# A change to a kernel

A Trainium2 kernel in raw Bass. Each change is traced through the code before it is run; then its result is given, and at the end why.

## The inputs

From the reference program:

~~~python
kernel_name = 'mk_decoder_preln_d2_seqx_r8_8f3ab1'
~~~

The reference program's inputs, by name, type and shape:

~~~text
x: float32 [32, 128, 128]
ctx_1024: float32 [32, 77, 128]
L0_attn_W_attn: float32 [128, 384]
L0_attn_b_attn: float32 [384]
L0_attn_W_proj: float32 [128, 128]
L0_attn_b_proj: float32 [128]
L0_xattn_ln1_w: float32 [128]
L0_xattn_ln1_b: float32 [128]
L0_xattn_ln2_w: float32 [128]
L0_xattn_ln2_b: float32 [128]
L0_xattn_Wq: float32 [128, 1024]
L0_xattn_Wkv: float32 [128, 2048]
L0_xattn_Wo: float32 [1024, 128]
L0_ffn_w_gate: float32 [384, 128]
L0_ffn_w_up: float32 [384, 128]
L0_ffn_w_down: float32 [128, 384]
L1_attn_w_qkv: float32 [384, 128]
L1_attn_w_out: float32 [128, 128]
L1_attn_b_out: float32 [128]
L1_xattn_Wq: float32 [128, 128]
L1_xattn_bq: float32 [128]
L1_xattn_Wkv: float32 [128, 256]
L1_xattn_bkv: float32 [256]
L1_xattn_Wproj: float32 [128, 128]
L1_xattn_bproj: float32 [128]
L1_ffn_gate_w: float32 [64, 128]
L1_ffn_gate_bias: float32 [64]
L1_ffn_eg_w: float32 [64, 64, 128]
L1_ffn_eu_w: float32 [64, 64, 128]
L1_ffn_ed_w: float32 [64, 128, 64]
L1_ffn_sg_w: float32 [128, 128]
L1_ffn_su_w: float32 [128, 128]
L1_ffn_sd_w: float32 [128, 128]
~~~

## The kernel

This version passes the check below. Parts that the changes do not touch are left out, as marked.

~~~python
from contextlib import ExitStack
import concourse.bass as bass
import numpy as np
from concourse import mybir
F32 = mybir.dt.float32
BF16 = mybir.dt.bfloat16
F32R = mybir.dt.float32r
I16 = mybir.dt.int16
U16 = mybir.dt.uint16
ALU = mybir.AluOpType
ACT = mybir.ActivationFunctionType
AX = mybir.AxisListType
B, T, C, L = 32, 128, 128, 77
H, D = 16, 8
HC, NC = 4, 4
# ... lines 16 to 18 left out
MASKED = -1e30
class Names:
    pass
def wait(engine, semaphore, value):
    if isinstance(semaphore, Count):
        semaphore, value = semaphore.semaphore, value + semaphore.before
    if not isinstance(value, int) or value > 0:
        engine.wait_ge(semaphore, value)
# ... lines 27 to 38 left out
        self.keys, self.cross, self.first_value, self.split_weights = keys, cross, first_value, split_weights
# ... lines 40 to 68 left out
        self.semaphore, self.before = semaphore, before
# ... lines 70 to 86 left out
        self.packed = count("packed", 48 * B)
# ... lines 88 to 91 left out
        self.scores = count("scores", NC * B)
# ... lines 93 to 95 left out
        self.scores_t = count("scores_t", NC * B)
# ... lines 97 to 107 left out
        self.measured = count("measured", B)
SLOTS = 4
RING = 3
FIRST, SECOND = slice(0, B // 2), slice(B // 2, B)
EARLY, REST = slice(0, 8), slice(8, B)
# ... lines 113 to 132 left out
def attention_tensor(pe, nc, m, a, tail=None, in_gap=None):
# ... lines 134 to 166 left out
    def scores(a, b, u, c):
# ... lines 168 to 174 left out
        nc.tensor.matmul(bank.rearrange("p (h k) -> p h k", h=HC), a.queries(b, c)[0:DATA], a.keys_of_heads(b, c)[0:DATA],
                         start=a.mask is None, stop=True)\
            .then_inc(s.scores.semaphore, 1)
# ... lines 178 to 183 left out
    def scores_t(a, b, u, c):
# ... lines 185 to 192 left out
        last.then_inc(s.scores_t.semaphore, 1)
# ... lines 194 to 213 left out
    def project_out(a, b):
        wait(pe, a.s.heads_s, b + 1)
        nc.tensor.matmul(m.back[:, 128:256], m.ot[:], a.wo, start=True, stop=True).then_inc(a.s.projected_out.semaphore, 1)
    def body(b, u):
        before, front = place(a, b - 1), place(a, b - u % 2 + a.ahead)
# ... lines 219 to 266 left out
    def run():
        front(4, 0, 0)
        for b in range(2):
            for c in range(NC):
                scores(a, b, b, c)
            wait(pe, a.s.max_s, b)
            transpose_maxima(a, b, 6)
        front(6, 1, 2)
        scores(a, 2, 2, 0)
        scores_t(a, 0, 0, 0)
        over_sequences(body)
    if a.earlier is None and a.paired:
        return opening, run
    if a.earlier is None:
# ... lines 281 to 293 left out
        scores(a, 2, 2, 0)
        pe.wait_ge(m.s.sloped, 16 * SLOTS + 16)
        scores_t(a, 0, 0, 0)
    over_sequences(body)
    if a.later is None:
# ... lines 299 to 307 stand in the diff
        wait(act, a.s.transposed, q + 2)
        wait(act, a.s.valued, q)
        if a.cross:
            nc.scalar.copy(m.ct[:, 0:2 * a.columns].rearrange("p (k t) -> p k t", k=2),
                           m.asked[:, 0:256].rearrange("p (k t) -> p k t", k=2)[:, :, 0:a.columns])
        nc.scalar.copy(m.xt[:], m.front[:, 0:256]).then_inc(a.s.inputs_t.semaphore, 2)
    def query(a, q, high):
# ... lines 315 to 317 left out
        else:
            wait(act, a.s.keyed, q + 2)
            wait(act, a.s.packed, 48 * q)
# ... lines 321 to 332 left out
    def exponentials(a, b, c):
        s, j = a.s, NC * b + c
        wait(act, s.scores_t, j + 1)
        wait(act, s.weighted, j - NC + 1)
        nc.scalar.activation(m.pt[0:a.keys, c, :, :].rearrange("p h t -> p (h t)"), m.flip[c % 2][0:a.keys, :],
                             ACT.Exp).then_inc(s.exped.semaphore, 1)
    def copy_sums(a, b):
        wait(act, a.s.weighted, NC * b + NC)
        wait(act, a.s.sums_t, b)
        nc.scalar.copy(m.ys[:], m.mixed[:]).then_inc(a.s.sums_s.semaphore, 1)
    def copy_heads(a, b):
# ... lines 344 to 346 left out
        nc.scalar.activation(m.ot[:], m.back[:, 0:128], ACT.Identity, bias=extra, scale=1.0).then_inc(a.s.heads_s.semaphore, 1)
    def body(b, u):
        before, front = place(a, b - 1), place(a, b - u % 2 + a.ahead)
# ... lines 350 to 378 left out
        root_scalar(act, nc, m, m.s, 10, at=EARLY)
# ... lines 380 to 384 left out
        root_scalar(act, nc, m, m.s, 11, at=REST)
# ... lines 386 to 409 left out
def attention_vector(dve, nc, m, a, link, rest_statistics=None, rest_norms=None, tail=None, in_gap=None):
    def normalise(a, q):
        wait(dve, a.s.transposed, q)
        for k in range(2):
            last = nc.vector.tensor_scalar(m.xn[:, k, :], tok(m.x, q + k), one(m.rstd, q + k), one(m.shift, q + k),
                                           ALU.mult, ALU.add)
        last.then_inc(a.s.normed.semaphore, 2)
# ... lines 417 to 422 left out
    def maxima(a, b, c):
        s, j = a.s, NC * b + c
        wait(dve, s.scores, j + 1)
# ... lines 426 to 430 left out
    def heads_out(a, b):
# ... lines 432 to 435 left out
        nc.vector.reciprocal(m.rs[:].unsqueeze(2), sums[:, :, SUM:SUM + 1]).then_inc(s.recips.semaphore, 1)
        wait(dve, s.recips, b + 1)
        nc.vector.tensor_tensor(m.o[:].rearrange("p (h d) -> p h d", d=D), sums[:, :, 0:D],
                                m.rs[:].unsqueeze(2).broadcast_to([128, H, D]), ALU.mult).then_inc(s.heads_out.semaphore, 1)
    def update(a, b):
        wait(dve, a.s.projected_out, b + 1)
        wait(dve, a.s.based, b + 1)
        nc.vector.tensor_tensor(tok(m.x, b), m.back[:, 128:256], tok(m.x, b), ALU.add)\
            .then_inc(a.s.updated.semaphore, 1)
    def statistics(a, b):
        wait(dve, a.s.updated, b + 1)
        nc.vector.bn_stats(m.stats[:, b, :] if isinstance(b, int) else
                           m.stats[:, bass.ds(b, 1), :].rearrange("p a k -> p (a k)"), tok(m.x, b))\
            .then_inc(a.s.measured.semaphore, 1)
# ... lines 450 to 454 left out
    def body(b, u):
        for c in range(NC):
# ... lines 457 to 463 left out
            if c == 1 and a.later is not None and isinstance(b, int) and b == B - a.ahead - 4:
                wait(dve, a.s.measured, B // 2)
# ... lines 466 to 468 left out
            if c == 1 and a.earlier is not None and isinstance(b, int) and b == 1:
                wait(dve, a.earlier.s.measured, B)
# ... lines 471 to 485 left out
    def opening(n):
        if n == 2:
            dve.wait_ge(m.fs.measured, 8)
# ... lines 489 to 496 left out
    def run():
        dve.wait_ge(m.fs.measured, B)
        variances(nc, m, m.s, link, m.stats, at=REST)
# ... lines 500 to 503 left out
        norms(nc, m, m.s, link, 11, m.stats, m.rstd, m.shift, at=REST)
# ... lines 505 to 534 left out
    if a.later is None:
# ... lines 536 to 542 left out
        wait(dve, a.s.measured, B)
def attention_pool(pool, nc, m, a, fill_later=None, tail=None):
# ... lines 545 to 599 left out
def attention_sync(sp, m, a, load_context=None, load_experts=None, load_more=None):
    def save(a, places, v):
        for src, rows, part in places:
            view = src[:] if src in (m.q_lo, m.k_lo) else src[:].bitcast(F32)
            sp.dma_start(rows[v, :, PART * part:PART * part + PART].rearrange("j r c t -> (r c) j t"),
                         view[:, 0:rows.shape[-1]]).then_inc(a.s.packed.semaphore, 16)
# ... lines 606 to 617 left out
    def load_rows(a, b):
        s, u, v = a.s, b % SLOTS, b // 2 % 2
        wait(sp, s.packed, 96 * (b // 2) + 96)
        wait(sp, s.scores_t, NC * (b - SLOTS) + NC)
        at = 128 * (b % 2)
# ... lines 623 to 627 left out
    def load_pair(a, p):
        s = a.s
        wait(sp, s.packed, 96 * p + 96)
        wait(sp, s.scores_t, NC * 2 * (p - RING + 1))
# ... lines 632 to 689 left out
    at = slice(k * 128, k * 128 + 128) if isinstance(k, int) else bass.ds(k * 128, 128)
# ... lines 691 to 707 left out
        self.scores = sem(f"{stage}_scores")
# ... lines 709 to 722 left out
        self.measured = sem(f"{stage}_measured")
# ... lines 724 to 736 left out
def wide_tensor(pe, nc, m, s, first):
# ... lines 738 to 749 left out
    def transpose_inputs(p, v, k, asked):
        pe.wait_ge(s.latents, 2 * p + 1)
        pe.wait_ge(s.contexts, 2 * p + 1)
        wait(pe, s.queries, asked)
        for part in range(2):
            last = nc.tensor.transpose(m.ask[:, 128 * part:128 * part + 128], m.kv[:, v, k, part, :], m.ident[:])
        last.then_inc(s.transposed, 1)
# ... lines 757 to 765 left out
    def scores(p, v, n):
# ... lines 767 to 777 left out
        for part in range(2):
# ... lines 779 to 790 left out
        for part in range(2):
# ... lines 792 to 805 left out
    def transpose_output(p, asked):
        pe.wait_ge(s.out_s, p + 1)
        wait(pe, s.queries, asked)
        for k in range(2):
            last = nc.tensor.transpose(m.ask[:, 128 * k:128 * k + 128], m.y[:, 128 * k:128 * k + 128], m.ident[:])
        last.then_inc(s.out_t, 1)
# ... lines 812 to 837 left out
    def tail(b, c):
# ... lines 839 to 856 left out
    def second_scores():
        scores(0, 0, 1)
    def run():
        pe.wait_ge(s.weight_lows, 8)
        pe.wait_ge(m.s.zeros, 6)
        over_pairs(body)
        weigh(PAIRS - 1, 1, STEPS - 1)
        project_out(PAIRS - 1, 1, XC - 1)
        transpose_output(PAIRS - 1, 0)
    return tail, second_scores, run
def wide_scalar(act, nc, m, s):
    def copy_inputs(p, v, k):
        act.wait_ge(s.transposed, 2 * p + k + 1)
        wait(act, s.scores, STEPS * (p - 1))
        nc.scalar.copy(m.kvt_hi[:, v, k, :], m.ask[:, 0:128])
        nc.scalar.copy(m.kvt[:, v, k, :], m.ask[:, 0:256]).then_inc(s.inputs_t, 1)
# ... lines 873 to 890 left out
    def copy_output(p):
        act.wait_ge(s.projected_out, XC * p + XC)
        wait(act, s.out_t, p)
        nc.scalar.copy(m.y[:], m.out[:, 0:256]).then_inc(s.out_s, 1)
# ... lines 895 to 917 left out
    def tail(b, c):
# ... lines 919 to 931 left out
    def first_exponentials(n):
        exponentials(0, 0, n)
    def run():
        over_pairs(body)
        copy_heads(PAIRS - 1, 1, XC - 1)
        copy_output(PAIRS - 1)
    return tail, first_exponentials, run
def wide_vector(dve, nc, m, s, first, link):
# ... lines 940 to 945 left out
    def normalise(p, i):
        k, b = i // 2, 2 * p + i // 2
        if i == 0:
            wait(dve, s.latents, 2 * p - 1)
            wait(dve, s.contexts, 2 * p - 1)
        if i % 2 == 0:
            last = nc.vector.tensor_scalar(m.xn[:, k, :], tok(m.x, b), one(m.rstd, b), one(m.shift, b), ALU.mult, ALU.add)
        else:
            last = nc.vector.tensor_scalar(m.cs[0:L, k, :], tok(m.ctx, b)[0:L], one(m.crstd, b, L),
                                           one(m.cshift, b, L), ALU.mult, ALU.add)
        last.then_inc(s.normed, 1)
# ... lines 957 to 981 left out
    def update(p):
        dve.wait_ge(s.out_t, p + 1)
        x = two(m.x, 2 * p)
        nc.vector.tensor_tensor(x, m.ask[:, 0:256], x, ALU.add).then_inc(s.updated, 1)
# ... lines 986 to 1041 left out
    def tail(b, c):
# ... lines 1043 to 1070 left out
    def run():
# ... lines 1072 to 1085 left out
def wide_pool(pool, nc, m, s, first):
# ... lines 1087 to 1096 left out
    def inputs(p, v, step):
# ... lines 1098 to 1115 left out
        else:
            pool.wait_ge(s.inputs_t, 2 * p + 2)
            nc.gpsimd.tensor_tensor(m.kvt_lo[:, v, :, :], m.kvt[:, v, :, 0:T], m.kvt_hi[:, v, :, :].bitcast(F32),
                                    ALU.subtract).then_inc(s.inputs_lo, 1)
# ... lines 1120 to 1125 left out
    def tail(b):
        if b == 27:
            wait(pool, first.packed, 48 * B)
            nc.gpsimd.memset(m.kv[:, :, :, 1, :], 0.0).then_inc(m.s.zeros, 1)
            pool.wait_ge(m.s.affine_in, 16 * 4)
        if b == 28:
            pool.wait_ge(m.s.zeros, 5)
            inputs(0, 0, 0)
        if b == 29:
            inputs(0, 0, 1)
        if b == 31:
            inputs(0, 0, 4)
    def run():
        wait(pool, first.scores_t, NC * B)
        inputs(0, 0, 2)
        inputs(0, 0, 3)
        wait(pool, first.weighted, NC * B)
        nc.gpsimd.memset(m.pw[:, :, :, KW:256], 0.0).then_inc(m.s.zeros, 1)
        probabilities(0, 0, 0)
        probabilities(0, 0, 1)
        over_pairs(body)
    return tail, run
FI, FT = 384, 3
GB = 4
G = B // GB
QW, QN = GB * T, G
QMAX, WQMAX, QBLOCK = 32767.0, 7.0, 32
MAGIC = 1.5 * 2.0 ** 23
class FeedForwardSemaphores:
    def __init__(self, sem, stage):
# ... lines 1156 to 1173 left out
        self.hidden = sem(f"{stage}_hidden")
        self.hidden_out = sem(f"{stage}_hidden_out")
        self.updated = sem(f"{stage}_updated")
        self.measured = sem(f"{stage}_measured")
(SX, IX, SU, FU, SG, FG, S2, F2, SO, FO) = range(10)
QUANTISE_STEPS = 16
def quantise_weights(dve, nc, m, n):
    w, at, count = (m.wug, 0, 2 * FT * C // QBLOCK) if n < 8 else (m.wdn, 24, FI // QBLOCK)
    flat, blocks = w[:], w[:].rearrange("p (n k) -> p n k", k=QBLOCK)
# ... lines 1183 to 1207 left out
def ffn_vector(dve, nc, m, s, link, opening):
# ... lines 1209 to 1222 left out
    def round_inputs(g):
# ... lines 1224 to 1231 left out
        nc.vector.tensor_scalar(rows, rows, col(IX), MAGIC, ALU.mult, ALU.add).then_inc(s.input_sums, 1)
# ... lines 1233 to 1252 left out
    def gated(n):
        dve.wait_ge(s.rounded_sigmoids, n + 1)
        nc.vector.tensor_tensor(block(m.gate, n), m.g16[:, n % 3, :], m.u16[:, n % 2, :], ALU.mult).then_inc(s.products, 1)
# ... lines 1256 to 1268 left out
    def hidden(n):
        dve.wait_ge(s.sums, n + 1)
        dve.wait_ge(s.ups, n + 1)
        nc.vector.scalar_tensor_tensor(block(m.gate, n), block(m.gate, n), MAGIC, block(m.up16, n),
                                       ALU.subtract, ALU.mult).then_inc(s.products, 1)
# ... lines 1274 to 1282 left out
    def round_hidden(n):
        dve.wait_ge(s.sums, G + n + 1)
        wait(dve, s.hidden_out, n - 1)
        nc.vector.tensor_scalar(m.sig[:, n % 2, :], block(m.gate, n), MAGIC, None, ALU.subtract).then_inc(s.hidden, 1)
    def update(n):
        dve.wait_ge(s.hidden_out, n + 1)
        x = block_x(m, n)
        nc.vector.scalar_tensor_tensor(x, m.bank[n % 4][:], col(SO), x, ALU.mult, ALU.add).then_inc(s.updated, 1)
    def statistics(n):
        dve.wait_ge(s.updated, n + 1)
        for b in range(GB * n, GB * n + GB):
            nc.vector.bn_stats(m.stats[:, b, :], tok(m.x, b)).then_inc(s.measured, 1)
# ... lines 1295 to 1305 left out
def ffn_scalar(act, nc, m, s):
    col = lambda k: m.scal[:, k:k + 1]
    def copy_inputs(g):
        act.wait_ge(s.transposed, g + 1)
        wait(act, s.projected, 2 * FT * (g - 1))
        nc.scalar.activation(m.rqt[:, g % 2, :], m.bank[6][:], ACT.Identity, bias=m.magic[:, 1:2]).then_inc(s.rounded_t, 1)
    def copies(g):
        for t in range(2 * FT):
            act.wait_ge(s.projected, 2 * FT * g + t + 1)
            at = g * BW + t % FT * QW
            nc.scalar.copy((m.up if t < FT else m.gate)[:, at:at + QW], m.bank[t][:]).then_inc(s.copied, 1)
            if t == 2 and g + 1 < G:
                copy_inputs(g + 1)
    def round_gate(n):
        wait(act, s.products, n - 2)
        nc.scalar.activation(m.g16[:, n % 3, :], block(m.gate, n), ACT.Identity, scale=col(FG)).then_inc(s.gates, 1)
    def sigmoid(n):
        act.wait_ge(s.gates, n + 1)
        wait(act, s.rounded_sigmoids, n - 1)
        nc.scalar.activation(m.sig[:, n % 2, :], m.g16[:, n % 3, :], ACT.Sigmoid, scale=col(SG)).then_inc(s.sigmoids, 1)
    def round_up(n):
        nc.scalar.activation(block(m.up16, n), block(m.up, n), ACT.Identity, scale=col(FU)).then_inc(s.ups, 1)
    def rounding_sum(n, k):
        nc.scalar.activation(block(m.gate, n), block(m.gate, n), ACT.Identity, bias=m.magic[:, 0:1], scale=col(k))\
# ... lines 1330 to 1366 left out
def ffn_tensor(pe, nc, m, s, opening):
# ... lines 1368 to 1375 left out
    def transpose_inputs(g):
        pe.wait_ge(s.input_sums, g + 1)
        wait(pe, s.rounded_t, g)
        for q in range(GB):
            last = nc.tensor.transpose(m.bank[6][:, q * 128:q * 128 + 128], m.rq[:, g % 2, q * 128:q * 128 + 128],
                                       m.ident[:])
        last.then_inc(s.transposed, 1)
# ... lines 1383 to 1395 left out
    def down(n):
        pe.wait_ge(s.hidden, n + 1)
# ... lines 1398 to 1412 left out
E, EK, EG, EGK = 64, 6, 8, 4
NT = E // 2 + 1
LAG = 3
SHARES = 4
class ExpertSemaphores:
    def __init__(self, sem, stage):
# ... lines 1419 to 1421 left out
        self.x_hi = sem(f"{stage}_x_hi")
        self.x_lo = sem(f"{stage}_x_lo")
        self.logits = sem(f"{stage}_logits")
        self.scores = sem(f"{stage}_scores")
# ... lines 1426 to 1430 left out
        self.share_in = [sem(f"{stage}_share_in{k}") for k in range(SHARES)]
# ... lines 1432 to 1440 left out
def moe_tensor(pe, nc, m, s):
    def transpose_inputs(g):
        pe.wait_ge(s.normed, g + 1)
        for q in range(GB):
            last = nc.tensor.transpose(m.misc[:, q * 128:q * 128 + 128], m.xg[:, q, :], m.ident[:])
        last.then_inc(s.x_t, 1)
    def logits(g):
        pe.wait_ge(s.x_f, g + 1)
        for q in range(GB):
            last = nc.tensor.matmul(m.misc[:, q * E:q * E + E], m.xf[:, q * 128:q * 128 + 128],
                                    m.gate_w[:], start=True, stop=True)
        last.then_inc(s.logits, 1)
    def transpose_shares(g):
        pe.wait_ge(m.s.route, ROUTE_STEPS * (g + 1))
        for q in range(GB // 2):
            last = nc.tensor.transpose(m.misc[:, q * 128:q * 128 + 128], m.w[:, q * 128:q * 128 + 128], m.ident[:])
        last.then_inc(s.shares_t, 1)
    def three(bank, w_hi, w_lo, x_hi, x_lo, first=True, last=True):
# ... lines 1459 to 1473 stand in the diff
    def project_down(g, k):
        n, tile = NT * g + k, slice(128 * k, 128 * k + 128)
        if k == 0:
            wait(pe, s.out_s, g)
        pe.wait_ge(s.los, n + 1)
        three(m.out_bank[:], m.w_hi[:, 2, tile], m.w_lo[:, 2, tile], m.h_hi[:, k % 3, :], m.h_lo[:, k % 3, :],
              first=k == 0, last=k == NT - 1).then_inc(s.downed, 1)
    def transpose_output(g):
        pe.wait_ge(s.out_s, g + 1)
        for q in range(GB):
            last = nc.tensor.transpose(m.misc[:, q * 128:q * 128 + 128], m.yt[:, q * 128:q * 128 + 128],
                                       m.ident[:])
        last.then_inc(s.out_t, 1)
# ... lines 1487 to 1493 stand in the diff
                project_down(g - 1, k - LAG + NT)
            if k == 5 and before:
# ... lines 1496 to 1498 left out
                transpose_inputs(g + 1)
            if k == 9 and after:
# ... lines 1501 to 1513 stand in the diff
    body(0, 0)
    body(1, 1)
    with engine.Fori(1, G // 2 - 1) as i:
        body(2 * i, 0)
        body(2 * i + 1, 1)
    body(G - 2, 0)
    body(G - 1, 1)
def moe_scalar(act, nc, m, s):
    def copy_inputs(g):
        act.wait_ge(s.x_t, g + 1)
        wait(act, s.x_lo, g)
        nc.scalar.copy(m.xf[:], m.misc[:]).then_inc(s.x_f, 1)
    def routing_scores(g):
        act.wait_ge(s.logits, g + 1)
        nc.scalar.activation(m.sg[:], m.misc[:, 0:GB * E], ACT.Sigmoid).then_inc(s.scores, 1)
    def copy_shares(g):
        act.wait_ge(s.shares_t, g + 1)
        wait(act, s.rows_saved, 32 * g)
        nc.scalar.copy(m.share_t[:], m.misc[:, 0:256]).then_inc(s.shares, 1)
# ... lines 1533 to 1538 left out
    def high_part(g, u, k):
        n = NT * g + k
        act.wait_ge(s.hiddens, n + 1)
        wait(act, s.downed, n - 2)
        nc.scalar.copy(m.h_hi[:, k % 3, :], m.h[:, (k + u) % 2, :]).then_inc(s.his, 1)
    def copy_output(g):
        act.wait_ge(s.downed, NT * (g + 1))
        nc.scalar.copy(m.yt[:], m.out_bank[:]).then_inc(s.out_s, 1)
    def body(g, u):
        before, after = group_exists(g - 1), group_exists(g + 1)
        for k in range(NT):
# ... lines 1550 to 1552 left out
            if k > 1:
                high_part(g, u, k - 2)
            elif before:
                high_part(g - 1, 1 - u, NT - 2 + k)
            if k == 7 and after:
                copy_inputs(g + 1)
            if k == 9 and after:
# ... lines 1560 to 1574 stand in the diff
            b = GB * g + q
            last = nc.vector.tensor_scalar(m.xg[:, q, :], tok(m.x, b), one(m.rstd, b), one(m.shift, b),
                                           ALU.mult, ALU.add)
# ... lines 1578 to 1584 stand in the diff
    def route(g, n):
        at = ROUTE_STEPS * g + n
        wait(dve, m.s.route, at)
        if n == 0:
            dve.wait_ge(s.scores, g + 1)
# ... lines 1590 to 1641 left out
        last.then_inc(m.s.route, 1)
# ... lines 1643 to 1649 left out
    def hidden(g, u, k):
        n = NT * g + k
        dve.wait_ge(s.products, n + 1)
        wait(dve, s.los, n - 1)
        here = (k + u) % 2
        if k < NT - 1:
            dve.wait_ge(s.share_in[k % SHARES], 16 * ((NT - 1) // SHARES * g + k // SHARES + 1))
            nc.vector.tensor_tensor(m.h[:, here, :], m.share_b[:, k % SHARES, :], m.h1[here][:], ALU.mult)\
                .then_inc(s.hiddens, 1)
        else:
            nc.vector.tensor_copy(m.h[:, here, :], m.h1[here][:]).then_inc(s.hiddens, 1)
    def update(g):
        dve.wait_ge(s.out_t, g + 1)
        for q in range(GB):
            x = tok(m.x, GB * g + q)
            nc.vector.tensor_tensor(x, m.misc[:, q * 128:q * 128 + 128], x, ALU.add)\
                .then_inc(s.updated, 1)
    def body(g, u):
        before, after = group_exists(g - 1), group_exists(g + 1)
        for k in range(NT):
# ... lines 1670 to 1674 left out
            if k == 2 and after:
                normalise(g + 1)
            if k == 6 and before:
                update(g - 1)
            if k == 8 and after:
# ... lines 1680 to 1697 stand in the diff
        pool.wait_ge(s.his, n + 1)
        nc.gpsimd.tensor_tensor(m.h_lo[:, k % 3, :], m.h[:, (k + u) % 2, :],
                                m.h_hi[:, k % 3, :].bitcast(F32), ALU.subtract).then_inc(s.los, 1)
    def body(g, u):
        for k in range(NT):
            if k > 0:
                low_part(g, u, k - 1)
            elif group_exists(g - 1):
# ... lines 1706 to 1715 stand in the diff
            sp.dma_start(m.share_rows[u].rearrange("e (p k t) -> k e p t", k=2, t=T)[k],
                         m.share_t[E * k:E * k + E, :]).then_inc(s.rows_saved, 16)
# ... lines 1718 to 1723 stand in the diff
    def store(g):
        sp.wait_ge(s.updated, GB * g + GB)
        first = g * GB if isinstance(g, int) else None
        dst = out[first:first + GB] if isinstance(g, int) else out[bass.ds(g * GB, GB)]
        src = x_view[:, first:first + GB, :] if isinstance(g, int) else x_view[:, bass.ds(g * GB, GB), :]
# ... lines 1729 to 1744 left out
def inverse_root(nc, m, s, link, n, value, out, p, at=slice(0, B)):
# ... lines 1746 to 1753 left out
def variances(nc, m, s, link, stats, p=128, at=slice(0, B)):
    st, t0, t1, var = stats[0:p, at], m.t0[0:p, at], m.t1[0:p, at], m.var[0:p, at]
    link(nc.vector.tensor_tensor(t0, st[:, :, 1], st[:, :, 4], ALU.subtract))
    link(nc.vector.tensor_tensor(t0, t0, t0, ALU.mult))
    link(nc.vector.tensor_tensor(t1, st[:, :, 2], st[:, :, 5], ALU.add))
    link(nc.vector.tensor_scalar(t1, t1, 1.0 / C, None, ALU.mult))
    link(nc.vector.scalar_tensor_tensor(var, t0, 0.25, t1, ALU.mult, ALU.add))
    nc.vector.tensor_scalar(m.vare[0:p, at], var, EPS, None, ALU.add).then_inc(s.to_root, 1)
def norms(nc, m, s, link, n, stats, rstd, shift, p=128, at=slice(0, B)):
    st, t0 = stats[0:p, at], m.t0[0:p, at]
    inverse_root(nc, m, s, link, n, m.vare[0:p, at], rstd[0:p, at], p, at)
    link(nc.vector.tensor_tensor(t0, st[:, :, 1], st[:, :, 4], ALU.add))
    link(nc.vector.scalar_tensor_tensor(shift[0:p, at], t0, -0.5, rstd[0:p, at], ALU.mult, ALU.mult))
def norm_vector(nc, m, s, link, n, stats, rstd, shift, p=128):
    variances(nc, m, s, link, stats, p)
    norms(nc, m, s, link, n, stats, rstd, shift, p)
def renorm_begin(nc, m, s, link, at):
    t0, rstd = m.t0[:, at], m.rstd[:, at]
    link(nc.vector.tensor_tensor(t0, rstd, rstd, ALU.mult))
    link(nc.vector.tensor_tensor(t0, t0, m.var[:, at], ALU.mult))
    nc.vector.tensor_scalar(m.vare[:, at], t0, EPS, None, ALU.add).then_inc(s.to_root, 1)
# ... lines 1775 to 1778 left out
def variance_step(nc, m, s, link, stats, p, at, i):
# ... lines 1780 to 1786 left out
    else:
        link(nc.vector.scalar_tensor_tensor(var, t0, 0.25, t1, ALU.mult, ALU.add))
        nc.vector.tensor_scalar(m.vare[0:p, at], var, EPS, None, ALU.add).then_inc(s.to_root, 1)
# ... lines 1790 to 1816 left out
def root_scalar(act, nc, m, s, n, p=128, at=slice(0, B)):
    act.wait_ge(s.to_root, n)
    nc.scalar.activation(m.root[0:p, at], m.vare[0:p, at], ACT.Sqrt).then_inc(s.rooted, 1)
def program(nc, io, out):
    arena = ExitStack()
    with arena:
        def sem(name):
            return arena.enter_context(nc.semaphore(name))
        def placer(stack):
            def sb(name, shape, dtype=F32):
                return stack.enter_context(nc.sbuf_tensor(name, shape, dtype))
            return sb
# ... lines 1829 to 1831 left out
        sb = placer(arena)
        m.x = sb("x", [128, B * C])
        m.stats = sb("stats", [128, B, 6])
        m.cstats = sb("cstats", [128, B, 6])
        m.rstd = sb("rstd", [128, B])
        m.shift = sb("shift", [128, B])
# ... lines 1838 to 1841 left out
        m.root = sb("root", [128, B])
# ... lines 1843 to 1850 left out
        m.c.root = sb("c_root", [128, B])
# ... lines 1852 to 1854 left out
        m.causal = sb("causal", [128, HC * T], BF16)
        m.xn = sb("xn", [128, 2, C])
        m.cs = sb("cs", [128, 4, C])
# ... lines 1858 to 1867 stand in the diff
        m.bases = sb("bases", [128, 3, C])
        m.cols = sb("cols", [128, 7])
        m.scal = sb("scal", [128, 10])
# ... lines 1871 to 1874 left out
        m.blocks = sb("blocks", [128, RING * H])
# ... lines 1876 to 1913 left out
        m.w_hi = sb("w_hi", [128, 3, NT * 128], F32R)
        m.w_lo = sb("w_lo", [128, 3, NT * 128], F32R)
        with ExitStack() as part:
            over = placer(part)
# ... lines 1918 to 1924 stand in the diff
        with ExitStack() as part:
            over = placer(part)
            m.g16 = over("g16", [128, 3, FT * QW], I16)
            m.u16 = over("u16", [128, 2, FT * QW], U16)
        m.score_hi = sb("score_hi", [128, XH, C], F32R)
        m.out_hi = sb("out_hi", [128, XH, C], F32R)
        with ExitStack() as part:
            over = placer(part)
# ... lines 1933 to 1947 stand in the diff
            m.kvt_hi = over("kvt_hi", [128, 2, 2, T], F32R)
            m.pw = over("pw", [128, 2, 2, 256])
            m.pwt_hi = over("pwt_hi", [128, 2, 512], F32R)
# ... lines 1951 to 1963 left out
            m.wug_t = over("wug_t", [128, 2 * FT * C])
            m.wdn_t = over("wdn_t", [128, FI])
        with ExitStack() as part:
# ... lines 1967 to 1995 stand in the diff
        m.k_lo = sb("k_lo", [128, 2 * T])
        m.xt = sb("xt", [128, 2 * T])
        m.ct = sb("ct", [128, 2 * T])
        m.vx = sb("vx", [128, 2, H, ROWS])
# ... lines 2000 to 2017 left out
        m.gate_bank, m.up_bank, m.h1, m.out_bank, m.misc = bank[0:2], bank[2:4], bank[4:6], bank[6], bank[7]
        m.s, m.es = Names(), Names()
# ... lines 2020 to 2029 left out
        m.s.stats = sem("all_stats")
# ... lines 2031 to 2035 left out
        m.s.route = sem("all_route")
        m.s.stored = sem("all_stored")
        m.es.split_hi, m.es.split = sem("experts_split_hi"), sem("experts_split")
        m.es.raw = [sem("experts_raw0"), sem("experts_raw1")]
        shared = {n: sem(f"attention_{n}") for n in AttentionSemaphores.NAMES}
        s0, s3, s4 = (AttentionSemaphores(shared, n) for n in range(3))
        s1, s2, s5 = WideSemaphores(sem, "wide"), FeedForwardSemaphores(sem, "ffn"), ExpertSemaphores(sem, "moe")
        m.fs = s2
        s4.copied = [sem("cross_copied0"), sem("cross_copied1")]
        col = lambda k: m.cols[:, k:k + 1]
        attn0 = Attention(
# ... lines 2047 to 2055 left out
        cross = Attention(
# ... lines 2057 to 2059 left out
        attn0.s, attn1.s, cross.s = s0, s3, s4
        attn1.later, cross.earlier = cross, attn1
# ... lines 2062 to 2093 left out
        with nc.Block() as block:
            @block.sync
            def _(sp):
                x_view = m.x[:].rearrange("t (b c) -> t b c", c=C)
# ... lines 2098 to 2122 left out
                def load_experts(k, u):
                    wait(sp, m.es.split, k - 1)
                    src = io["experts"][k] if isinstance(k, int) else io["experts"][bass.ds(k, 1)].rearrange("a p n c -> p (a n) c")
                    sp.dma_start(m.raw[:, u, :, :], src).then_inc(m.es.raw[u], 16)
# ... lines 2127 to 2133 left out
                def load_context(q):
                    v = q // 2 % 2
                    wait(sp, s4.transposed, q - 2)
                    sp.dma_start(m.cs[0:L, 2 * v:2 * v + 2, :], io["ctx_1024"][q:q + 2].rearrange("a t c -> t a c"))\
                        .then_inc(s4.copied[v], 16)
                sp.wait_ge(m.s.zeros, 9)
# ... lines 2140 to 2146 stand in the diff
                def fill(k_diag, u):
                    columns = k_diag.shape[-1]
                    return nc.gpsimd.tensor_copy(k_diag[:, u, :, :, :].rearrange("p h c t -> p (h c) t"),
                                                 m.blocks[:, 0:H].unsqueeze(2).broadcast_to([128, H, columns]))
# ... lines 2151 to 2167 left out
                tail, run_wide = wide_pool(pool, nc, m, s1, s0)
                attention_pool(pool, nc, m, attn0, tail=tail)
                run_wide()
                pool.wait_ge(m.s.wide_in, m.wide_loads)
                ffn_pool(pool, nc, m, s2)
                clear_values(7)
# ... lines 2174 to 2182 stand in the diff
                    nc.scalar.dma_start(dst, src).then_inc(m.s.weights, 16)
                act.wait_ge(m.s.weights, m.weights_in)
                for u in range(2):
                    last = nc.scalar.copy(m.k_diag0[:, u, :, :, :].rearrange("p h c t -> p (h c) t"),
                                          m.blocks[:, 0:H].unsqueeze(2).broadcast_to([128, H, T]))
# ... lines 2188 to 2190 left out
                tail, first_exponentials, run_wide = wide_scalar(act, nc, m, s1)
                attention_scalar(act, nc, m, attn0, lambda: root_scalar(act, nc, m, m.s, 2, at=slice(per, B)),
                                 tail, first_exponentials)
                run_wide()
# ... lines 2195 to 2203 stand in the diff
                def first_statistics(b):
                    nc.vector.bn_stats(m.stats[:, b, :], tok(m.x, b)).then_inc(m.s.stats, 1)
                def rest_statistics():
# ... lines 2207 to 2227 left out
                tail, first_maxima, run_wide = wide_vector(dve, nc, m, s1, s0, link)
                attention_vector(dve, nc, m, attn0, link, rest_statistics, rest_norms, tail, first_maxima)
                run_wide()
                norm_vector(nc, m, m.s, link, 9, m.stats, m.rstd, m.shift)
# ... lines 2232 to 2253 stand in the diff
    rel = (at[None, :] - at[:, None]).astype(np.float32)
    slope = 2.0 ** -np.arange(1, H + 1, dtype=np.float32)
    future = rel > 0
    hidden = np.where(future, np.float32(MASKED), np.float32(0))
    causal = np.repeat(hidden[:, None, :], HC, 1)
    alibi = at[None, :] * slope[:, None]
    alibi = np.where(future[:, None, :], np.float32(MASKED), alibi[None])
    blocks = np.zeros((128, RING, HC, NC), np.float32)
# ... lines 2262 to 2273 left out
def layouts(w):
    place = np.arange(C)
    order = 32 * (place // HC % NC) + D * (place % HC) + place // (NC * HC)
    def packed(a, parts):
# ... lines 2278 to 2281 left out
    def up(a, shared):
        pairs = a.reshape(E // 2, 2, 64, C).transpose(0, 2, 1, 3).reshape(E // 2, 128, C)
        return np.concatenate([pairs, shared[None]]).transpose(0, 2, 1)
# ... lines 2285 to 2314 left out
~~~

## The check

Each version is built for the chip and then run in the instruction-level simulator with its race detector on. The run must end, and the outputs must be finite and agree with the reference within bounds. A version can fail by a data race, a semaphore race, a deadlock, NaN or inf, wrong values, a read of memory that it has not written, or a refusal by the build. The simulator fills memory that was never written with NaN and refuses most reads of bytes that still belong to an earlier tile. The race detector takes semaphore waits and drains, with what follows from them, as order. Queue order serves between TensorE's matmuls and transposes, except in the row-tile case below; on another engine it does not order a compute instruction's write after an earlier compute instruction's read, whatever the distance. It also counts as data races, when nothing orders them, two engines on one PSUM bank and 32-partition quadrant, reads included; two matmuls from different row tiles of one tiling mode into one bank and quadrant; and two Pool instructions in which different Q7 cores both read or both write the same 16 partitions, the cores being counted from each operand's start partition. A wait on an engine's compute instruction covers its earlier compute instructions. Most reads of SBUF or PSUM bytes last written under another tensor's name are refused, padding included.

## Change 1, to the kernel above

~~~diff
--- before.py
+++ after.py
@@ -299,9 +299,13 @@
         weigh(a, B - 1, SLOTS - 1, 2)
         weigh(a, B - 1, SLOTS - 1, 3)
         if in_gap is not None:
-            in_gap()
+            in_gap(0)
         transpose_sums(a, B - 1)
+        if in_gap is not None:
+            in_gap(1)
         transpose_heads(a, B - 1)
+        if in_gap is not None:
+            in_gap(2)
         project_out(a, B - 1)
 def attention_scalar(act, nc, m, a, rest_roots=None, tail=None, in_gap=None):
     def copy_inputs(a, q):
@@ -1459,15 +1463,18 @@
         nc.tensor.matmul(bank, w_hi, x_hi, start=first, stop=False)
         nc.tensor.matmul(bank, w_hi, x_lo, start=False, stop=False)
         return nc.tensor.matmul(bank, w_lo, x_hi, start=False, stop=last)
-    def project(g, u, k):
+    def gate(g, u, k):
         n, tile = NT * g + k, slice(128 * k, 128 * k + 128)
         if k == 0:
             pe.wait_ge(s.x_hi, g + 1)
             pe.wait_ge(s.x_lo, g + 1)
         wait(pe, s.silus, n - 1)
-        x_hi, x_lo = m.x_hi[:, u, :], m.x_lo[:, u, :]
+        x_hi, x_lo = m.x_hi[u][:], m.x_lo[u][:]
         three(m.gate_bank[(k + u) % 2][:], m.w_hi[:, 0, tile], m.w_lo[:, 0, tile], x_hi, x_lo)\
             .then_inc(s.gated, 1)
+    def up(g, u, k):
+        n, tile = NT * g + k, slice(128 * k, 128 * k + 128)
+        x_hi, x_lo = m.x_hi[u][:], m.x_lo[u][:]
         wait(pe, s.products, n - 1)
         three(m.up_bank[(k + u) % 2][:], m.w_hi[:, 1, tile], m.w_lo[:, 1, tile], x_hi, x_lo)\
             .then_inc(s.upped, 1)
@@ -1487,7 +1494,9 @@
     def body(g, u):
         before, after = group_exists(g - 1), group_exists(g + 1)
         for k in range(NT):
-            project(g, u, k)
+            if not isinstance(g, int) or g > 0 or k > 1:
+                gate(g, u, k)
+                up(g, u, k)
             if k >= LAG:
                 project_down(g, k - LAG)
             elif before:
@@ -1501,13 +1510,29 @@
                 logits(g + 1)
             if k == 28 and after:
                 transpose_shares(g + 1)
-    transpose_inputs(0)
-    logits(0)
-    transpose_shares(0)
-    over_groups(pe, body)
-    for k in range(NT - LAG, NT):
-        project_down(G - 1, k)
-    transpose_output(G - 1)
+    def tail(b, c):
+        if (b, c) == (27, 0):
+            transpose_inputs(0)
+        if (b, c) == (28, 0):
+            logits(0)
+        if (b, c) == (31, 1):
+            transpose_shares(0)
+    def gap(n):
+        if n == 0:
+            pe.wait_ge(m.es.split, 2)
+            gate(0, 0, 0)
+        elif n == 1:
+            up(0, 0, 0)
+        else:
+            gate(0, 0, 1)
+    def run():
+        up(0, 0, 1)
+        pe.wait_ge(m.es.split, B + 1)
+        over_groups(pe, body)
+        for k in range(NT - LAG, NT):
+            project_down(G - 1, k)
+        transpose_output(G - 1)
+    return tail, gap, run
 def group_exists(g):
     return not isinstance(g, int) or 0 <= g < G
 def over_groups(engine, body):
@@ -1560,15 +1585,31 @@
                 routing_scores(g + 1)
             if k == 28 and after:
                 copy_shares(g + 1)
-    copy_inputs(0)
-    routing_scores(0)
-    copy_shares(0)
-    over_groups(act, body)
-    high_part(G - 1, 1, NT - 2)
-    high_part(G - 1, 1, NT - 1)
-    copy_output(G - 1)
+            if k == 6 and isinstance(g, int) and g == 0:
+                root_scalar(act, nc, m, m.s, 15, at=REST)
+    def first_exponentials():
+        act.wait_ge(s.logits, 1)
+        nc.scalar.activation(m.sg[:], m.misc[:, 0:GB * E], ACT.Exp, scale=-1.0).then_inc(s.scores, 1)
+    def tail(b, c):
+        if (b, c) == (25, 2):
+            root_scalar(act, nc, m, m.s, 14, at=EARLY)
+        if (b, c) == (27, 1):
+            copy_inputs(0)
+        if (b, c) == (28, 1):
+            first_exponentials()
+        if (b, c) == (31, 2):
+            copy_shares(0)
+    def gap(n):
+        if n == 0:
+            nc.scalar.activation(m.c.root[:, 0:H], m.blocks[:, 0:H], ACT.Silu)
+    def run():
+        over_groups(act, body)
+        high_part(G - 1, 1, NT - 2)
+        high_part(G - 1, 1, NT - 1)
+        copy_output(G - 1)
+    return tail, gap, run
 ROUTE_STEPS = 16
-def moe_vector(dve, nc, m, s):
+def moe_vector(dve, nc, m, s, cross, link):
     def normalise(g):
         wait(dve, s.x_t, g)
         for q in range(GB):
@@ -1578,7 +1619,7 @@
         last.then_inc(s.normed, 1)
     def split_inputs(g, u):
         dve.wait_ge(s.x_f, g + 1)
-        nc.vector.tensor_copy(m.x_hi[:, u, :], m.xf[:]).then_inc(s.x_hi, 1)
+        nc.vector.tensor_copy(m.x_hi[u][:], m.xf[:]).then_inc(s.x_hi, 1)
     rows = lambda t, n: t[:].rearrange("p (q n) -> p q n", n=n)
     def wide(t, n):
         return t.unsqueeze(2).broadcast_to([128, GB, n])
@@ -1680,18 +1721,39 @@
                 split_inputs(g + 1, 1 - u)
             if 11 <= k < 11 + ROUTE_STEPS and after:
                 route(g + 1, k - 11)
-    normalise(0)
-    split_inputs(0, 0)
-    for n in range(ROUTE_STEPS):
-        route(0, n)
-    over_groups(dve, body)
-    hidden(G - 1, 1, NT - 1)
-    update(G - 1)
+            if k == 10 and isinstance(g, int) and g == 0:
+                norms(nc, m, m.s, link, 15, m.stats, m.rstd, m.shift, at=REST)
+    def first_scores():
+        dve.wait_ge(s.scores, 1)
+        link(nc.vector.tensor_scalar(m.sg[:], m.sg[:], 1.0, None, ALU.add))
+        link(nc.vector.reciprocal(m.sg[:], m.sg[:]))
+    def tail(b, c):
+        if (b, c) == (24, 0):
+            wait(dve, cross.measured, 8)
+            variances(nc, m, m.s, link, m.stats, at=EARLY)
+        if (b, c) == (26, 0):
+            norms(nc, m, m.s, link, 14, m.stats, m.rstd, m.shift, at=EARLY)
+        if (b, c) == (26, 2):
+            wait(dve, cross.packed, 48 * B)
+            normalise(0)
+        if (b, c) == (27, 3):
+            split_inputs(0, 0)
+        if (b, c) == (28, 2):
+            first_scores()
+        if b in (29, 30):
+            for n in range(2 * NC * (b - 29) + 2 * c, 2 * NC * (b - 29) + 2 * c + 2):
+                route(0, n)
+    def run():
+        variances(nc, m, m.s, link, m.stats, at=REST)
+        over_groups(dve, body)
+        hidden(G - 1, 1, NT - 1)
+        update(G - 1)
+    return tail, run
 def moe_pool(pool, nc, m, s):
     def split_inputs(g, u):
         pool.wait_ge(s.x_hi, g + 1)
         wait(pool, s.logits, g + 1)
-        nc.gpsimd.tensor_tensor(m.x_lo[:, u, :], m.xf[:], m.x_hi[:, u, :].bitcast(F32), ALU.subtract)\
+        nc.gpsimd.tensor_tensor(m.x_lo[u][:], m.xf[:], m.x_hi[u][:].bitcast(F32), ALU.subtract)\
             .then_inc(s.x_lo, 1)
     def low_part(g, u, k):
         n = NT * g + k
@@ -1706,10 +1768,14 @@
                 low_part(g - 1, 1 - u, NT - 1)
             if k == 10 and group_exists(g + 1):
                 split_inputs(g + 1, 1 - u)
-    split_inputs(0, 0)
-    over_groups(pool, body)
-    low_part(G - 1, 1, NT - 1)
-def moe_sync(sp, m, s, out, x_view):
+    def tail(b):
+        if b == 29:
+            split_inputs(0, 0)
+    def run():
+        over_groups(pool, body)
+        low_part(G - 1, 1, NT - 1)
+    return tail, run
+def moe_sync(sp, m, s, cross, out, x_view):
     def save_shares(g, u):
         sp.wait_ge(s.shares, g + 1)
         for k in range(2):
@@ -1718,6 +1784,8 @@
     def load_share(g, u, k):
         if k == 0:
             sp.wait_ge(s.rows_saved, 32 * g + 32)
+        if isinstance(g, int) and g == 0 and k < SHARES:
+            wait(sp, cross.scores_t, NC * (B - 4 if k < 2 else B - 2))
         wait(sp, s.hiddens, NT * g + k - SHARES + (k >= SHARES))
         pair = m.share_rows[u, 2 * k:2 * k + 2, :].rearrange("e t -> (e t)").unsqueeze(0).broadcast_to([64, 2 * 512])
         sp.dma_start(m.share_b[:, k % SHARES, :], pair).then_inc(s.share_in[k % SHARES], 16)
@@ -1858,10 +1926,15 @@
         m.nmax = sb("nmax", [128, 2, HC])
         m.sums = sb("sums", [128, 2, H])
         m.v0 = sb("v0", [128, B])
-        m.w0 = sb("w0", [128, 3 * C])
-        m.w0o = sb("w0o", [128, C])
-        m.w3 = sb("w3", [128, 3 * C])
-        m.w3o = sb("w3o", [128, C])
+        with ExitStack() as part:
+            over = placer(part)
+            m.w0 = over("w0", [128, 3 * C])
+            m.w0o = over("w0o", [128, C])
+            m.w3 = over("w3", [128, 3 * C])
+            m.w3o = over("w3o", [128, C])
+        m.x_lo0 = sb("x_lo0", [128, 512], F32R)
+        m.sg = sb("sg", [128, GB * E])
+        m.sc = sb("sc", [128, GB * E])
         m.w4q = sb("w4q", [128, C])
         m.w4kv = sb("w4kv", [128, 2 * C])
         m.w4o = sb("w4o", [128, C])
@@ -1918,7 +1991,22 @@
             m.unused = over("unused", [128, 2])
         with ExitStack() as part:
             over = placer(part)
+            m.unused_front = over("unused_front", [128, NC * 2 * T])
             m.share_b = over("share_b", [128, SHARES, 512])
+            m.ms = over("ms", [128, GB * E])
+            m.w = over("w", [128, GB * E])
+            m.share_t = over("share_t", [128, 256])
+            m.gs = over("gs", [128, GB * EG])
+            m.ga = over("ga", [128, GB * EG])
+            m.ge = over("ge", [128, GB * EG])
+            m.gp = over("gp", [128, GB * EG])
+            m.gq = over("gq", [128, GB * EG])
+            m.g8 = over("g8", [128, GB, 8])
+            m.m8 = over("m8", [128, GB, 8])
+            m.na = over("na", [128, GB])
+            m.tw = over("tw", [128, GB])
+            m.tx = over("tx", [128, GB])
+            m.ty = over("ty", [128, GB])
         with ExitStack() as part:
             over = placer(part)
             m.q_pack2 = over("q_pack2", [128, RING, NC, 2, T], F32R)
@@ -1933,15 +2021,9 @@
             m.raw = over("raw", [128, 2, 3, 128])
         m.wug = sb("wug", [128, 2 * FT * C])
         m.wdn = sb("wdn", [128, FI])
-        with ExitStack() as part:
-            over = placer(part)
-            m.ys = over("ys", [128, NC * T])
-            m.o = over("o", [128, C])
-            m.ot = over("ot", [128, T])
-        m.sa = sb("sa", [128, GB * E])
-        m.se = sb("se", [128, GB * E])
-        m.sp = sb("sp", [128, GB * E])
-        m.sq = sb("sq", [128, GB * E])
+        m.ys = sb("ys", [128, NC * T])
+        m.o = sb("o", [128, C])
+        m.ot = sb("ot", [128, T])
         with ExitStack() as part:
             over = placer(part)
             m.kv = over("kv", [128, 2, 2, 2, C])
@@ -1967,29 +2049,19 @@
             over = placer(part)
             m.xg = over("xg", [128, GB, C])
             m.xf = over("xf", [128, 512])
-            m.x_hi = over("x_hi", [128, 2, 512], F32R)
-            m.x_lo = over("x_lo", [128, 2, 512], F32R)
-            m.share_t = over("share_t", [128, 256])
+            m.x_hi0 = over("x_hi0", [128, 512], F32R)
+            m.x_hi1 = over("x_hi1", [128, 512], F32R)
+            m.x_lo1 = over("x_lo1", [128, 512], F32R)
             m.sl = over("sl", [128, 2, 512])
             m.h = over("h", [128, 2, 512])
             m.h_hi = over("h_hi", [128, 3, 512], F32R)
             m.h_lo = over("h_lo", [128, 3, 512], F32R)
+            m.sa = over("sa", [128, GB * E])
+            m.se = over("se", [128, GB * E])
+            m.sp = over("sp", [128, GB * E])
+            m.sq = over("sq", [128, GB * E])
             m.yt = over("yt", [128, 512])
-            m.sg = over("sg", [128, GB * E])
-            m.sc = over("sc", [128, GB * E])
-            m.ms = over("ms", [128, GB * E])
-            m.w = over("w", [128, GB * E])
-            m.gs = over("gs", [128, GB * EG])
-            m.ga = over("ga", [128, GB * EG])
-            m.ge = over("ge", [128, GB * EG])
-            m.gp = over("gp", [128, GB * EG])
-            m.gq = over("gq", [128, GB * EG])
-            m.g8 = over("g8", [128, GB, 8])
-            m.m8 = over("m8", [128, GB, 8])
-            m.na = over("na", [128, GB])
-            m.tw = over("tw", [128, GB])
-            m.tx = over("tx", [128, GB])
-            m.ty = over("ty", [128, GB])
+        m.x_hi, m.x_lo = (m.x_hi0, m.x_hi1), (m.x_lo0, m.x_lo1)
         m.q_hi = sb("q_hi", [128, 2 * T], F32R)
         m.q_lo = sb("q_lo", [128, 2 * T])
         m.k_hi = sb("k_hi", [128, 2 * T], F32R)
@@ -2140,7 +2212,7 @@
                 attention_sync(sp, m, attn1, load_context)
                 attention_sync(sp, m, cross, load_context, load_experts)
                 load_experts(B, 0)
-                moe_sync(sp, m, s5, out, x_view)
+                moe_sync(sp, m, s5, s4, out, x_view)
                 sp.wait_ge(m.s.stored, 16 * G)
             @block.gpsimd
             def _(pool):
@@ -2174,9 +2246,10 @@
                 pool.wait_ge(m.s.zeros, 9)
                 attention_pool(pool, nc, m, attn1, fill_later)
                 wait(pool, s3.scores_t, NC * B)
-                attention_pool(pool, nc, m, cross)
+                tail, run_experts = moe_pool(pool, nc, m, s5)
+                attention_pool(pool, nc, m, cross, tail=tail)
                 split_experts(pool, nc, m, m.es, B, 0)
-                moe_pool(pool, nc, m, s5)
+                run_experts()
             @block.scalar
             def _(act):
                 for dst, src in first_loads:
@@ -2195,9 +2268,9 @@
                 root_scalar(act, nc, m, m.s, 9)
                 ffn_scalar(act, nc, m, s2)
                 attention_scalar(act, nc, m, attn1)
-                attention_scalar(act, nc, m, cross)
-                root_scalar(act, nc, m, m.s, 14)
-                moe_scalar(act, nc, m, s5)
+                tail, gap, run_experts = moe_scalar(act, nc, m, s5)
+                attention_scalar(act, nc, m, cross, tail=tail, in_gap=gap)
+                run_experts()
             @block.vector
             def _(dve):
                 link = Chain(dve, m.s.chain)
@@ -2232,22 +2305,22 @@
                 opening, run_attention = attention_vector(dve, nc, m, attn1, link)
                 ffn_vector(dve, nc, m, s2, link, opening)
                 run_attention()
-                attention_vector(dve, nc, m, cross, link)
-                norm_vector(nc, m, m.s, link, 14, m.stats, m.rstd, m.shift)
-                moe_vector(dve, nc, m, s5)
+                tail, run_experts = moe_vector(dve, nc, m, s5, s4, link)
+                attention_vector(dve, nc, m, cross, link, tail=tail)
+                run_experts()
             @block.tensor
             def _(pe):
                 pe.wait_ge(m.s.zeros, 4)
                 tail, second_scores, run_wide = wide_tensor(pe, nc, m, s1, s0)
-                attention_tensor(pe, nc, m, attn0, tail, second_scores)
+                attention_tensor(pe, nc, m, attn0, tail, lambda n: second_scores() if n == 0 else None)
                 run_wide()
                 pe.wait_ge(m.s.wide_in, m.wide_loads)
                 opening, run_attention = attention_tensor(pe, nc, m, attn1)
                 ffn_tensor(pe, nc, m, s2, opening)
                 run_attention()
-                attention_tensor(pe, nc, m, cross)
-                pe.wait_ge(m.es.split, B + 1)
-                moe_tensor(pe, nc, m, s5)
+                tail, gap, run_experts = moe_tensor(pe, nc, m, s5)
+                attention_tensor(pe, nc, m, cross, tail, gap)
+                run_experts()
 def constants():
     eye = np.eye(128, dtype=np.float32)
     at = np.arange(T)
~~~

### Trace

1. The hunks in order.
- `attention_tensor`: `in_gap()` becomes `in_gap(0)`, `(1)`, `(2)` around the last transposes.
- `moe_tensor`: `project` is split into `gate` (banks 0, 1) and `up` (banks 2, 3). Group 0's first two tiles move into `gap` and `run`, and transposes and logits into `tail`.
- `moe_scalar`: `tail`, a Silu in `gap`, Exp for group 0's scores, roots 14 and 15.
- `moe_vector`: EARLY and REST norms, `first_scores`, `route(0, n)` in `tail`.
- `moe_pool`: `split_inputs(0, 0)` at b 29.
- `moe_sync`: a wait on `cross.scores_t`.
- Memory: `x_lo0`, `sg`, `sc` over `w0`..`w3o`; routing buffers after `share_b`; `ys`, `o`, `ot` kept; `sa`..`sq` beside the expert buffers; `x_hi`, `x_lo` become tuples.
- Program: the new calls.

2. Call forms. Attention 0 passes `lambda n: second_scores() if n == 0 else None`, so its old work happens once. `first_exponentials(n)` already took an argument, as the new scalar `gap(n)` does. `m.x_hi[u]` indexes a tuple with u equal to 0 or 1, Python integers even inside `Fori`. These close.

3. Which group-0 tiles are issued, and how often? `gap` gives gate 0, up 0, gate 1; `run` gives up 1. `body(0, 0)` skips k 0 and 1 through `g > 0 or k > 1`. Thus `gated` and `upped` each rise once per tile, in the order 1, 2, 3. The waits `silus, n - 1` and `products, n - 1` are -1 and 0, which `wait` omits. No increment is lost or doubled.

4. Are expert tiles 0 and 1 ready? The gap waits `m.es.split` at 2. `load_experts(k, u)` waits `split` at k - 1 before refilling one of two raw slots, so the count is one per k; 2 covers k 0 and 1, which are the columns 0:256 read. The complete wait, B + 1 = 33, comes before k = 2. That closes.

5. Do the early expert chains form a cycle? DVE (26,2) waits for all packs, then raises `normed`. PE (27,0) transposes; ACT (27,1) copies to `xf`; DVE (27,3) makes `x_hi`. PE (28,0) makes logits, ACT (28,1) Exp, DVE (28,2) finishes the scores. Pool 29 waits `x_hi` 1 and `logits` 1. Every edge goes forward in (b, c). The pack wait depends on the front running well ahead: `front(4...)` and `front(6...)` precede body 0 in `run`, so a lead of eight is indicated, putting sequences 30 and 31 before b 26. `over_sequences`, the value of `ahead` and the placement of the tail calls are left out. No cycle shows.

6. Routing order. At b 29 the range is 2c, 2c+1, giving steps 0..7; at b 30, 8..15. That is ROUTE_STEPS = 16. PE (31,1) waits route 16, and ACT (31,2) waits `shares_t`. In `first_scores`, +1 and reciprocal are linked; `variances` relies on a link being complete when the next instruction starts, so step 0 sees the final `sg`. 1/(1+exp(-x)) is the sigmoid. Finite ordinary logits keep it within fp32.

7. Norm ranges. EARLY is 0:8, groups 0 and 1. `normalise(1)` at g 0, k 2 reads sequences 4..7, which EARLY covers. REST is rooted by ACT at k 6 and finished by DVE at k 10, before `normalise(2)` at g 1, k 2. The `to_root` counts 14 and 15 follow the two `variances` calls. DVE waits `cross.measured` 8 first, covering the statistics and its earlier reads of `rstd[0:8]`. The remaining statistics are covered by the retained `wait(dve, a.s.measured, B)`. It holds.

8. `x_lo0`, `sg`, `sc`. The old four tensors are 1536 + 512 + 1536 + 512 = 4096 bytes. The new ones are 2048 + 1024 + 1024 = 4096. `w0` and `w3` are read by attention 0 and 1 on PE; the new writers follow PE's `logits`, issued later in cross. The Trainium skill's TensorE page says matmuls start and complete in program order, so those reads precede. Each new tensor is fully written first.

9. `share_b` on `q_pack2`. One ring slot is 4·2·128·4 = 4096 bytes, and `unused_front` is 4096. So `share_b[0:2]` lies on slot 1 and `share_b[2:4]` on slot 2. Pairs 13, 14, 15 use slots 1, 2, 0. Pair 13 ends with sequence 27, `NC * 28 = NC * (B - 4)`; pair 14 with 29, `NC * (B - 2)`. The added wait has exactly those values.

10. Do the routing buffers beyond 12288 hit something live? `ms`, `w`, `share_t` take 3072; five group arrays 640; `g8`, `m8` 256; four small ones 64: 4032, ending at about 16320. The `q_pack2` block holds only that tensor: hunk line numbers put it at 1924 and the next block starts at 1925. `score_hi` and `out_hi` occupy the same base later. XH is not printed; 16 would make them 16384. A total under 12288 would already put `raw` over live `q_pack2`, and 8 would do that, so 16 fits. The suspicion closes on that inference.

11. Early tensors over attention's staging. `xg` 0..2048 covers `q_hi`, `q_lo`; `xf` covers `k_hi`, `k_lo`; `x_hi0` covers `xt`, `ct`. The DVE waits `cross.packed` at 48·32 before `xg`, so the saves are done, and `xf` inherits this through `normed` and `x_t`. PE reads of `xt` and `ct` precede PE (27,0). `x_hi1`, `x_lo1`, which would meet `vx`, are first written for group 1, after cross. ACT's `sl` waits `gated` 1, after the last `weigh`. `ys`, `o`, `ot` are no longer overlaid by `sa`, as the last transposes require.

12. Where do `sa`..`sq` land? The offset is 10240 + 4096 + 4096 + 6144 + 6144 = 30720, to 34816. `route(0, n)` may write them at b 29 and 30, while cross runs. What the attention stack has there is in lines 2000 to 2017, left out. This stays open; nothing printed shows a live tensor there.

13. PSUM. Does gate 0 in bank 0 meet a reader? The bank map of attention is left out. The positions follow consumption: n 0 follows the final weigh, after scores and exponentials; n 1 follows the transpose of copied sums, when `mixed` has been read; n 2 follows the head transpose, which needs DVE's read of the sums. Bank 3 is written after `project_out` is issued, so it must not be `back`. The Trainium skill's PSUM page makes any two engines on one bank and quadrant a collision, so this is the sharpest unseen point, with bank 7 at (27,0). No printed line shows an overlap.

14. Remaining operands. The Silu writes 16 columns of `c.root` (32 wide) from loaded `blocks`; nothing printed reads the result afterwards. Pool touches only SBUF. SBUF: `w0` region unchanged; the old `sa`..`sq` 4096 at that point become 3072 of `ys`, `o`, `ot`.
The expert block loses `share_t`, `sg`, `sc`, `ms`, `w`, the small arrays and half of `x_lo`, and gains 4096, so it does not grow.

15. Weighing: no fault is established. The riskiest printed access is `share_b` over the still active ring, closed by `wait(sp, cross.scores_t, NC * (B - 4 if k < 2 else B - 2))`. The unseen places are the bytes under `sa` and the bank map; a race there would be the first alternative. The forecast is a pass.

Verdict before the run: it passes the check (chance of passing: 69 in 100).

### Result

The version passed the check. It also gave the right result on a Trainium2 chip.

## Why change 1 passed

A near version failed with a data race:

~~~text
RaceCondition: Single-core race (core 0)
WRITE(xg) without proper synchronization with prior op READ(q_hi) that updates attention_packed to 4560, but this WRITE only waited on attention_packed >= 4512. The prior op is SDMA packets on HWDGE queue of SP (qSPDynamicHW) engines 0,1,2,3,4,5,6,7,8,9,10,11,12,13,14,15 (#677 on engine 0).
Prior Instruction I-1024 :  SP DMACopy out=[dt.float32@q_rows2_set+114688:[[256, 32], [24576, 4], [1, 256]]] in=[dt.float32@q_hi_set:[[256, 128], [1, 1], [1, 256]]] queue=qSPDynamicHW mode=Copy oob_is_err=True cce_op=AluOpType.bypass single_packet=False ant_dge_precooked=False  update:S[attention_packed]+=16
[cut]
~~~

From that version to this one:

~~~diff
--- before.py
+++ after.py
@@ -1735,4 +1735,5 @@
             norms(nc, m, m.s, link, 14, m.stats, m.rstd, m.shift, at=EARLY)
         if (b, c) == (26, 2):
+            wait(dve, cross.packed, 48 * B)
             normalise(0)
         if (b, c) == (27, 3):
~~~

`normalise(0)` in the DVE `tail` now writes `m.xg` at (26, 2), while cross attention is still running. `m.xg` is first in its block and takes 2048 bytes, the same bytes as `m.q_hi` and `m.q_lo` (1024 each). SP's `save` reads those tiles by DMA. The line that holds is `wait(dve, cross.packed, 48 * B)`.

The near version lacks only that line. `packed` is shared by three attentions, each adding 48 * 32 = 1536, so cross starts at 3072 and ends at 4608. The racing write knew 4512 = 3072 + 48 * 30, the value of `wait(act, a.s.packed, 48 * q)` at q = 30, which likely reached DVE through later semaphores. The q_hi save that raises it to 4560 belongs to the last pair. Waiting for 4608 covers all six of that pair's saves.

The deciding rule comes from the message and the check: a DMA read on SP's queue must be finished, by a waited semaphore, before another engine overwrites its source. The DMA skill page gives the full completion count as the ordering.

In the passing kernel before this change, `normalise(0)` ran after cross attention and its `wait(dve, a.s.measured, B)`; the updates counted there very likely depended on `load_pair`, whose calls are left out and which waits `96 * p + 96`.

The trace in hindsight. The forecast was right. Step 11 decided it: "The DVE waits `cross.packed` at 48·32 before `xg`, so the saves are done", with the overlay of `xg` on `q_hi` and `q_lo` recounted correctly. Step 15 ranked `share_b` as riskiest; the near run failed at `xg`. Steps 5, 12 and 13 rested on left-out lines, and step 10 on a guess that XH is 16. The pass settles for the simulator the bytes under `sa`, the bank map, the routing buffers' end and the feared cycle of the pack wait; the chip run gave the right result too.

To carry over. When a compute step is moved earlier into a phase whose staging buffers share its bytes, check that it waits for the last outgoing DMA reading those buffers, counting the shared semaphore's base and the last pair's increments.
